# A change to a kernel

A Trainium2 kernel in raw Bass. Each change is traced through the code before it is run; then its result is given, and at the end why.

## The inputs

The reference program's inputs, by name, type and shape:

~~~text
x: float32 [16, 128, 256]
ctx_2048: float32 [16, 128, 256]
pos_BxS2: int32 [16, 128]
itok_BxS_4096_4607: int32 [16, 128]
L0_ffn_w1: float32 [1024, 256]
L0_ffn_w2: float32 [256, 1024]
L1_xattn_Wq: float32 [2048, 256]
L1_xattn_Wk: float32 [512, 256]
L1_xattn_Wv: float32 [512, 256]
L1_xattn_Wo: float32 [256, 2048]
L1_xattn_q_norm_w: float32 [128]
L1_xattn_k_norm_w: float32 [128]
L1_ffn_w1: float32 [704, 256]
L1_ffn_w2: float32 [704, 256]
L1_ffn_w3: float32 [256, 704]
~~~

## The kernel

This version passes the check below. Parts that the changes do not touch are left out, as marked.

~~~python
from contextlib import ExitStack
import concourse.bass as bass
from concourse import mybir
F32 = mybir.dt.float32
F16 = mybir.dt.float16
BF16 = mybir.dt.bfloat16
I32 = mybir.dt.int32
ALU = mybir.AluOpType
ACT = mybir.ActivationFunctionType
AX = mybir.AxisListType
P = 128
BATCHES = 16
D = 256
# ... lines 14 to 21 left out
    def __init__(self, i, per, off, total, before=0, first=0):
        self.i, self.per, self.off, self.total = i, per, off, total
        self.before, self.first = before, first
# ... lines 25 to 41 left out
def wait(eng, sem, value):
    if isinstance(value, Count):
        assert value.least > 0, (sem, value.least)
        eng.wait_ge(sem, value.value)
    elif value > 0:
        eng.wait_ge(sem, value)
def wait_alone(core, eng, *signals):
    assert all(value.least > 0 for _, value in signals if isinstance(value, Count)), signals
    signals = [(sem, eng.to_reg(value.value) if isinstance(value, Count) else value) for sem, value in signals]
    if any(not isinstance(value, int) for _, value in signals):
        eng.wait_ge(core.consts_ready, 1)
    for sem, value in signals:
        if not isinstance(value, int) or value > 0:
            eng.wait_ge(sem, value)
def units(eng, total, per, lag, body, before=0, peeled=None):
# ... lines 57 to 65 left out
class Core:
    def __init__(self, nc, ctx):
        self.nc, self.ctx = nc, ctx
        self.psum = ctx.enter_context(nc.psum_tensor("psum", [P, 8, 512], F32))
# ... lines 70 to 72 left out
        self.part_done = self.sem("part_done")
    def sb(self, name, shape, dt=F32):
        return self.ctx.enter_context(self.nc.sbuf_tensor(name, shape, dt))
    def local(self, name, shape, dt=F32):
        rows, *free = shape
        size = 1
        for n in free:
            size *= n
        words = -(-size * {F32: 4, I32: 4, F16: 2, BF16: 2}[dt] // 4)
        at, self.used = self.used, self.used + words
        assert self.used <= ARENA, (name, self.used)
        got = self.arena[0:rows, at:at + words]
        if dt != F32:
            got = got.bitcast(dt)
        names = " ".join(f"d{k}" for k in range(len(free)))
        if len(free) > 1:
            got = got.rearrange(f"p ({names}) -> p {names}", **{f"d{k}": n for k, n in enumerate(free)})
        return got
    def new_part(self):
        self.used = 0
    def sem(self, name):
        return self.ctx.enter_context(self.nc.semaphore(name))
    def bank(self, n, dt=F32):
        b = self.psum[:, n, :]
        return b if dt == F32 else b.bitcast(dt)
def end_part(core, n):
    def barrier(eng):
        eng.drain().then_inc(core.part_done, 1)
        eng.wait_ge(core.part_done, 5 * (n + 1))
    return barrier
def constants(core):
    c = core
    c.ident = c.sb("ident", [P, P])
    c.ident_h = c.sb("ident_h", [P, P], F16)
    c.ones_h = c.sb("ones_h", [P, P], F16)
    c.minus_off = c.sb("minus_off", [P, P], F16)
    c.same_head = c.sb("same_head", [P, P])
    c.low_half = c.sb("low_half", [P, 1])
    c.high_half = c.sb("high_half", [P, 1])
    c.minus_half = c.sb("minus_half", [P, 16])
    c.ones = c.sb("ones", [P, P])
    c.consts_ready = c.sem("consts_ready")
    step = c.sem("consts_step")
    def pool(eng):
        eng.memset(c.ident[:, :], 0.0).then_inc(step, 1)
        eng.memset(c.same_head[:, :], 1.0).then_inc(step, 1)
        eng.memset(c.minus_half[:, :], -0.5).then_inc(step, 1)
        eng.memset(c.ones[:, :], 1.0).then_inc(step, 1)
        eng.memset(c.ones_h[:, :], 1.0).then_inc(step, 1)
        eng.memset(c.minus_off[:, :], -OFFSET / P).then_inc(step, 1)
        eng.wait_ge(step, 6)
        eng.affine_select(out=c.ident[:, :], in_=c.ident[:, :], compare_op=ALU.not_equal, fill=1.0,
                          base=0, pattern=[[-1, P]], channel_multiplier=1).then_inc(step, 1)
        same = c.same_head[:, :].rearrange("p (h d) -> p h d", d=16)
        eng.affine_select(out=same, in_=same, compare_op=ALU.is_ge, fill=0.0, base=0,
                          pattern=[[-16, 8], [0, 16]], channel_multiplier=1).then_inc(step, 1)
        eng.wait_ge(step, 8)
        eng.affine_select(out=same, in_=same, compare_op=ALU.is_ge, fill=0.0, base=15,
                          pattern=[[16, 8], [0, 16]], channel_multiplier=-1).then_inc(step, 1)
        eng.wait_ge(step, 9)
        eng.tensor_copy(c.ident_h[:, :], c.ident[:, :]).then_inc(step, 1)
        even = c.same_head[:, :].rearrange("p (h d) -> p h d", d=32)
        eng.tensor_tensor(c.low_half[:, :], even[:, 0, 0:1], even[:, 1, 0:1], ALU.add).then_inc(step, 1)
        eng.wait_ge(step, 11)
        eng.tensor_tensor(c.high_half[:, :], even[:, 2, 0:1], even[:, 3, 0:1], ALU.add).then_inc(step, 1)
        eng.wait_ge(step, 12)
        eng.tensor_tensor(c.low_half[:, :], c.low_half[:, :], c.high_half[:, :], ALU.add).then_inc(step, 1)
        eng.wait_ge(step, 13)
        eng.tensor_scalar(c.high_half[:, :], c.low_half[:, :], -1.0, 1.0, ALU.mult, ALU.add)\
           .then_inc(c.consts_ready, 1)
    return pool
def part_a(core, x_in, ctx_in):
    c, nc = core, core.nc
    HEADS, HD = 8, 16
    TINY = 1e-24
# ... lines 148 to 156 stand in the diff
    eps = c.local("eps_a", [P, 1])
    log_var = c.local("log_var_a", [P, 1])
# ... lines 159 to 177 stand in the diff
    LEN_BANK, VT_BANK = c.bank(6), c.bank(7)
    UNITS = (0, 2, 1, 3)
    v_rows = lambda b: v_t[:, b % SLOTS, :, :, 0:HD]
    def values_of(b, k, h):
        m = k * HEADS // 2 + h // 2
        both = v_t[:, b % SLOTS, m, :, :].rearrange("p s d -> p (s d)")
        return both[:, 32 * (h % 2):32 * (h % 2) + 32]
    def batch(s, lag):
        b = s - lag
        return b if 0 <= b < BATCHES else None
    def sync(eng):
        def load(b):
            n = b % SLOTS
            wait(eng, S["unit"], b - SLOTS + 1)
            wait(eng, S["vt"], b - SLOTS + 1)
            eng.dma_start(c.x_rows[:, b, :], x_in[b, :, :]).then_inc(loaded[n], 16)
            eng.dma_start(yc[:, n, 1, :], ctx_in[b, :, :]).then_inc(loaded[n], 16)
        for b in range(AHEAD):
            load(b)
        for s in range(STEPS):
# ... lines 198 to 220 stand in the diff
        eng.memset(v_t[:, :, :, :, :], 0.0).then_inc(S["consts"], 1)
        eng.wait_ge(S["consts"], 2)
        eng.memset(ones_at[:, 0, 0:HD], 1.0).then_inc(S["consts"], 1)
        eng.memset(ones_at[:, 1, HD:2 * HD], 1.0).then_inc(S["consts"], 1)
        for s in range(STEPS):
            b = batch(s, ROWS)
            if b is not None:
                both = yc[:, b % SLOTS, :, :].rearrange("p a n -> p (a n)")
                eng.wait_ge(S["y"], b + 1)
                wait(eng, S["sums"], b - 1)
# ... lines 231 to 246 stand in the diff
            if b is not None:
                eng.wait_ge(S["ratio"], b + 1)
                eng.tensor_tensor(c.x_rows[:, b, :], c.x_rows[:, b, :], ratio[:, b % 2, :], ALU.add)\
                   .then_inc(S["out"], 1)
    def scalar(eng):
        eng.preload_act_table_set("natural_log_exp_and_others")
        eng.wait_ge(S["consts"], 1)
        def exponential(b, m):
            eng.wait_ge(S["scores"], 4 * b + m + 1)
            wait(eng, S["values"], 2 * (b - 1) + m // 2 + 1)
            eng.activation(probs[:, m, :, :, :].rearrange("p a b n -> p (a b n)"),
                           score_banks(m).rearrange("p a n -> p (a n)"), ACT.Exp, scale=5.0).then_inc(S["exps"], 1)
        for s in range(STEPS):
            main, ahead = batch(s, MAIN), batch(s, MAIN - 1)
            if main is not None:
                exponential(main, 2)
            b = batch(s, ROWS)
            if b is not None:
                eng.wait_ge(S["stats"], 2 * (b + 1))
                wait(eng, S["rstd"], 2 * b)
                eng.activation(log_var[:, :], mv[:, b % 2, 1:2], ACT.Ln, bias=eps[:, :]).then_inc(S["rstd"], 1)
                eng.wait_ge(S["rstd"], 2 * b + 1)
                wait(eng, S["y"], b)
                eng.activation(rstd[:, :], log_var[:, :], ACT.Exp, scale=-0.5).then_inc(S["rstd"], 1)
            if main is not None:
                exponential(main, 3)
            b = batch(s, UNIT)
            if b is not None:
                p = b % 2
                eng.wait_ge(S["clipped"], b + 1)
                eng.activation(length[:, p, :], length[:, p, :], ACT.Ln, scale=LIFT).then_inc(S["rlen"], 1)
                eng.wait_ge(S["rlen"], 2 * b + 1)
                eng.activation(LEN_BANK, length[:, p, :], ACT.Exp, scale=-0.5).then_inc(S["rlen"], 1)
            if ahead is not None:
# ... lines 281 to 287 stand in the diff
                b = done
                eng.wait_ge(S["values"], 2 * (b + 1))
                wait(eng, S["ratio"], b - 1)
                eng.reciprocal(inverse[:, b % 2, :], value_bank(b)[:, D:2 * D]).then_inc(S["inverse"], 1)
            if unit is not None:
                b = unit
                eng.wait_ge(S["sums"], b + 1)
                wait(eng, S["rlen"], 2 * (b - 1))
                eng.tensor_scalar(length[:, b % 2, :], LEN_BANK, TINY, None, ALU.max).then_inc(S["clipped"], 1)
            if done is not None:
                b = done
                eng.wait_ge(S["inverse"], b + 1)
                wait(eng, S["out"], b - 1)
                eng.tensor_tensor(ratio[:, b % 2, :], value_bank(b)[:, 0:D], inverse[:, b % 2, :], ALU.mult)\
                   .then_inc(S["ratio"], 1)
            b = batch(s, ROWS)
            if b is not None:
                eng.wait_ge(S["rstd"], 2 * (b + 1))
                wait(eng, S["unit"], b - SLOTS + 1)
                wait(eng, S["sq"], b - SLOTS + 1)
                eng.tensor_scalar(yc[:, b % SLOTS, 0, :], c.x_rows[:, b, :], mv[:, b % 2, 0:1], rstd[:, :],
                                  ALU.subtract, ALU.mult).then_inc(S["y"], 1)
            if unit is not None:
                b = unit
                eng.wait_ge(S["vt"], b + 1)
                wait(eng, S["values"], 2 * (b - SLOTS + 1))
                wait(eng, S["ctx"], 2 * (b - SLOTS + 1))
# ... lines 315 to 324 stand in the diff
                wait(eng, S["stats"], 2 * (b - 1))
                eng.bn_stats(stats[:, b % 2, :], c.x_rows[:, b, :]).then_inc(S["stats"], 1)
                eng.wait_ge(S["stats"], 2 * b + 1)
                wait(eng, S["y"], b - 1)
                wait(eng, S["rstd"], 2 * (b - 1))
                eng.bn_aggr(mv[:, b % 2, :], stats[:, b % 2, :]).then_inc(S["stats"], 1)
    def tensor(eng):
        eng.wait_ge(c.consts_ready, 1)
# ... lines 333 to 344 stand in the diff
            eng.wait_ge(S["exps"], 4 * b + 2 * half + 2)
            if half == 0:
                eng.wait_ge(S["v"], b + 1)
                wait(eng, S["ratio"], b - 1)
            for k in range(2):
                for kind in range(2):
                    for m in (2 * half, 2 * half + 1):
                        for j in range(2):
                            h = 4 * j + UNITS[m]
                            r = 32 * (h // 2)
                            w = values_of(b, k, h) if kind == 0 else ones_at[:, half, :]
                            mm = eng.matmul(value_bank(b)[r:r + 32, D * kind:D * kind + D], w, probs[:, m, j, k, :],
                                            start=(half == 0 and k == 0 and kind == 0), stop=(half == 1 and k == 1 and kind == 1))
            mm.then_inc(S["values"], 1)
        for s in range(STEPS):
            main, ahead, b = batch(s, MAIN), batch(s, MAIN - 1), batch(s, UNIT)
            if main is not None:
                scores(main, 2)
            if b is not None:
                n = b % SLOTS
                eng.wait_ge(loaded[n], 32 * (b // SLOTS + 1))
                wait(eng, S["v"], b)
                for k in range(2):
                    t = eng.transpose(VT_BANK[:, P * k:P * k + P], yc[:, n, 1, P * k:P * k + P], c.ident[:, :])
                t.then_inc(S["vt"], 1)
                eng.wait_ge(S["sq"], b + 1)
                wait(eng, S["unit"], b)
                eng.matmul(LEN_BANK, c.same_head[:, :], sq[:, b % 2, :], start=True, stop=True)\
                   .then_inc(S["sums"], 1)
            if main is not None:
                scores(main, 3)
                values(main, 0)
            if ahead is not None:
                scores(ahead, 0)
                scores(ahead, 1)
            if main is not None:
                values(main, 1)
    return sync, pool, scalar, vector, tensor
class Ternary:
    def __init__(self, core, name, dram, k):
        self.name, self.dram, self.k = name, dram, k
        self.outs, self.ins = dram.shape
        self.blocks, self.chunks = -(-self.outs // P), -(-self.ins // P)
        self.t = core.sb("t_" + name, [P, self.chunks, self.blocks * P], F16)
        self.colsum = core.sb("cs_" + name, [P, self.outs], F16)
        self.mean = None
def prepare_ternary(core, drams):
    c = core
    M = [Ternary(c, name, dram, k) for k, (name, dram) in enumerate(drams)]
    c.ternary = {m.name: m for m in M}
    colsum = c.local("colsum_w", [P, len(M)])
    c.w_mean = c.sb("w_mean", [P, len(M)])
    per = c.local("per_w", [P, len(M)])
    for m in M:
        m.mean = c.w_mean[:, m.k:m.k + 1]
    raw = [c.local("raw_" + m.name, [P, m.blocks, m.ins]) for m in M]
    q = [c.local("q_" + m.name, [P, m.blocks, m.ins], F16) for m in M]
    loaded = [c.sem(f"w_loaded{m.k}") for m in M]
    S = {n: c.sem("w_" + n) for n in ("padded", "sums", "total", "mean", "per", "scaled", "clipped", "quant",
                                      "turned", "evicted", "summed", "colsum")}
    GROUPS = [(m, k, range(a, min(a + 8, m.blocks))) for m in M for k in range(m.chunks)
              for a in range(0, m.blocks, 8)]
    BANKS = 3
    PIECES = [(m, a, min(a + 512, m.outs)) for m in M for a in range(0, m.outs, 512)]
    FINISHED = {m.name: max(n for n, g in enumerate(GROUPS) if g[0] is m) + 1 for m in M}
# ... lines 410 to 418 left out
    def pool(eng):
        for m, r in zip(M, raw):
            eng.wait_ge(S["per"], m.k + 1)
            arrived(eng, m)
            eng.tensor_scalar(r[:, :, :], r[:, :, :], per[:, m.k:m.k + 1], ROUND, ALU.mult, ALU.add)\
               .then_inc(S["scaled"], 1)
    def vector(eng):
# ... lines 426 to 429 left out
        for m, r in zip(M, raw):
            arrived(eng, m)
            eng.tensor_reduce(colsum[:, m.k:m.k + 1], r[:, :, :], AX.XY, ALU.add, apply_absolute_value=True)\
               .then_inc(S["sums"], 1)
        eng.wait_ge(S["total"], 1)
        for m in M:
            eng.tensor_scalar(m.mean, c.bank(7)[:, m.k:m.k + 1], 1.0 / (m.outs * m.ins), 1e-5, ALU.mult, ALU.max)\
# ... lines 437 to 440 left out
        for m, r in zip(M, raw):
            eng.wait_ge(S["scaled"], m.k + 1)
            eng.tensor_scalar(r[:, :, :], r[:, :, :], ROUND - 1.0, ROUND + 1.0, ALU.max, ALU.min)\
               .then_inc(S["clipped"], 1)
        for n, (m, k, blocks) in enumerate(GROUPS):
            w = min(P, m.ins - k * P)
            eng.wait_ge(S["turned"], n + 1)
            eng.tensor_copy(m.t[0:w, k, blocks[0] * P:(blocks[-1] + 1) * P],
                            c.bank(n % BANKS, F16)[0:w, 0:len(blocks) * P]).then_inc(S["evicted"], 1)
    def scalar(eng):
        for m, r, t in zip(M, raw, q):
            eng.wait_ge(S["clipped"], m.k + 1)
            eng.activation(t[:, :, :], r[:, :, :], ACT.Copy, bias=-ROUND).then_inc(S["quant"], 1)
        for n, (m, a, z) in enumerate(PIECES):
            eng.wait_ge(S["summed"], n + 1)
            eng.activation(m.colsum[:, a:z], c.bank(n % BANKS)[:, 0:z - a], ACT.Copy).then_inc(S["colsum"], 1)
    def tensor(eng):
        eng.wait_ge(c.consts_ready, 1)
        eng.wait_ge(S["sums"], len(M))
        eng.matmul(c.bank(7)[:, 0:len(M)], c.ones[:, :], colsum[:, :], start=True, stop=True)\
           .then_inc(S["total"], 1)
        for n, (m, k, blocks) in enumerate(GROUPS):
# ... lines 463 to 466 left out
            for j, blk in enumerate(blocks):
                t = eng.transpose(c.bank(n % BANKS, F16)[0:w, P * j:P * j + P], q[m.k][:, blk, k * P:k * P + w],
                                  c.ident_h[:, :])
            t.then_inc(S["turned"], 1)
        for n, (m, a, z) in enumerate(PIECES):
# ... lines 472 to 474 left out
            for k in range(m.chunks):
                w = min(P, m.ins - k * P)
                mm = eng.matmul(c.bank(n % BANKS)[:, 0:z - a], c.ones_h[0:w, :], m.t[0:w, k, a:z],
                                start=(k == 0), stop=(k == m.chunks - 1))
            mm.then_inc(S["summed"], 1)
    return sync, pool, scalar, vector, tensor
def ffn_signals(c):
    S = {n: c.sem(f"ffn_{n}") for n in (
        "guards", "stats", "mean", "yc", "mx1", "mx2", "g", "inv", "a", "am", "ram", "mul", "dq", "q1", "q2",
        "wide", "gelu", "act", "ss2", "narrow", "out")}
    c.ffn_reached = {**{n: 0 for n in S}, "turned": 0, **{("turned2", p): 0 for p in range(3)}}
    turned1 = [c.sem(f"ffn_turned1{p}") for p in range(2)]
    turned2 = [c.sem(f"ffn_turned2{p}") for p in range(3)]
    return S, turned1, turned2, c.sem("ffn_kept")
def part_ffn(core, name, up, gate, down, x_dram):
# ... lines 490 to 496 left out
    ROWS, SMALL, INNER, DOWN, LAST = 1, 2, 4, 9, 10
    STEPS = N + LAST
    SLOTS = 6
    yc = c.local("yc_" + name, [P, 2, D])
# ... lines 501 to 503 left out
    q1 = c.local("q1_" + name, [P, 2, D], F16)
    q2 = c.local("q2_" + name, [P, 2, CHUNKS2 * P], F16)
    q1_t = c.local("q1t_" + name, [P, 2, 2, P], F16)
    q2_t = c.local("q2t_" + name, [P, 3, CHUNKS2, P], F16)
    stats = c.local("stats_" + name, [P, 2, 6])
    mv = c.local("mv_" + name, [P, SLOTS, 2])
    minus_mean = c.local("mm_" + name, [P, SLOTS, 1])
    small = {n: c.local(f"{n}_{name}", [P, SLOTS, 2]) for n in ("v", "g", "inv", "mx", "a", "am", "ram", "mul", "dq")}
    dq_gate = c.local("dqg_" + name, [P, SLOTS, 1])
    worth = c.local("worth_" + name, [P, 3])
    guard = c.local("guard_" + name, [P, 2, 2])
    S, turned1, turned2, kept = c.ffn_signals
# ... lines 516 to 519 left out
    c.ffn_reached = {n: base[n] + by for n, by in (
        ("guards", 2 + 3 if gate is None else 3 + 4 + (CHUNKS2 * P > WIDE)), ("turned", 16 * (N // 2)),
        *((("turned2", p), 16 * len(range(p, N, 3))) for p in range(3)),
        ("stats", N), ("mean", 3 * N), ("yc", N), ("mx1", N), ("mx2", N), ("q1", N), ("q2", N), ("wide", N),
# ... lines 524 to 526 left out
    HALF = WIDE // 2
    down_bank = lambda t: c.bank(t % 2)[:, 0:D]
# ... lines 529 to 537 left out
    def pair(s, lag):
# ... lines 539 to 542 left out
        return j % SLOTS, slice(0 if first else 1, 2 if second else 1)
    def pairs_before(s, lag):
        return sum(pair(n, lag) is not None for n in range(s))
    def sync(eng):
        for s in range(STEPS + 1):
# ... lines 548 to 559 left out
            t = tile(s, LAST)
# ... lines 561 to 565 left out
    def pool(eng):
        if gate is None:
            eng.memset(guard[:, 0, 0:1], 1e-24 / D * LN_EPS).then_inc(S["guards"], 1)
# ... lines 569 to 577 left out
        for s in range(STEPS + 1):
            at = pair(s, ROWS)
            if at:
                slot, cols = at
                eng.wait_ge(S["g"], base["g"] + pairs_before(s, ROWS) + 1)
# ... lines 583 to 585 left out
            if t is not None:
# ... lines 587 to 589 left out
                eng.tensor_scalar(q1[:, t % 2, :], yc[:, t % 2, :], small["mul"][:, t % SLOTS, 0:1], OFFSET,
                                  ALU.mult, ALU.add).then_inc(S["q1"], 1)
            t = tile(s, SMALL + K)
            if t is not None:
# ... lines 594 to 596 left out
                eng.tensor_scalar(q2[:, t % 2, 0:WIDE], act2[:, t % 4, :], small["mul"][:, (t + K) % SLOTS, 1:2], OFFSET,
                                  ALU.mult, ALU.add).then_inc(S["q2"], 1)
    def scalar(eng):
        def centre(t):
# ... lines 601 to 604 left out
            eng.activation(yc[:, t % 2, :], c.x_rows[:, t, :], ACT.Identity, bias=minus_mean[:, t % SLOTS, :])\
               .then_inc(S["yc"], 1)
        def square(t):
            eng.wait_ge(S["act"], base["act"] + t + 1)
            eng.wait_ge(S["ss2"], base["ss2"] + t)
            eng.activation(junk[:, :], act2[:, t % 4, :], ACT.Square, scale=WIDE**-0.5,
                           accum_out=small["v"][:, (t + K) % SLOTS, 1:2]).then_inc(S["ss2"], 1)
        for s in range(STEPS + 1):
            if gate is not None:
                if tile(s, INNER + 1) is not None:
                    square(tile(s, INNER + 1))
                if tile(s, ROWS) is not None:
                    centre(tile(s, ROWS))
            t = tile(s, INNER)
            if t is not None:
                eng.wait_ge(S["wide"], base["wide"] + t + 1)
                if gate is None:
                    eng.wait_ge(S["dq"], base["dq"] + t + 1)
                    eng.activation(act1[:, t % 2, :], up_view(t), ACT.Gelu, scale=small["dq"][:, t % SLOTS, 0:1])\
# ... lines 624 to 630 left out
                else:
# ... lines 632 to 634 left out
                    eng.activation(act1[:, t % 2, :], gate_view(t), ACT.Silu, scale=dq_gate[:, t % SLOTS, :])\
                       .then_inc(S["gelu"], 1)
    def vector(eng):
        means = [up.mean, down.mean] + ([gate.mean] if gate is not None else [])
        for n, m in enumerate(means):
            eng.tensor_copy(worth[:, n:n + 1], m).then_inc(S["guards"], 1)
        eng.wait_ge(S["guards"], base["guards"] + len(means) + (3 if gate is None else 4) + (CHUNKS2 * P > WIDE))
        def largest(k, t):
            slot = t % SLOTS if k == 1 else (t + K) % SLOTS
            src = yc[:, t % 2, :] if k == 1 else act2[:, t % 4, :]
            eng.tensor_reduce(small["mx"][:, slot, k - 1:k], src, AX.X, ALU.max, apply_absolute_value=True)\
               .then_inc(S[f"mx{k}"], 1)
        dq_done = 0
        for s in range(STEPS + 1):
            at = pair(s, ROWS)
            if at:
                slot, cols = at
                if tile(s, ROWS) is not None:
                    eng.wait_ge(S["mean"], base["mean"] + 3 * tile(s, ROWS) + 2)
                if tile(s, ROWS + K) is not None:
                    eng.wait_ge(S["ss2"], base["ss2"] + tile(s, ROWS + K) + 1)
# ... lines 656 to 658 left out
                else:
                    eng.tensor_tensor(small["a"][:, slot, cols], small["v"][:, slot, cols], guard[:, 1, cols], ALU.mult)\
                       .then_inc(S["a"], 1)
                    eng.wait_ge(S["a"], base["a"] + pairs_before(s, ROWS) + 1 + pairs_before(s, SMALL))
# ... lines 663 to 666 left out
            if now:
# ... lines 668 to 673 left out
                eng.tensor_tensor(small["a"][:, slot, cols], small["mx"][:, slot, cols], small["inv"][:, slot, cols],
                                  ALU.mult).then_inc(S["a"], 1)
            t = tile(s, LAST)
            if t is not None:
                eng.wait_ge(S["narrow"], base["narrow"] + t + 1)
                eng.wait_ge(S["dq"], base["dq"] + t + K + 1 + (0 if gate is None else min(t + K + 1, N)))
                eng.scalar_tensor_tensor(c.x_rows[:, t, :], down_bank(t), small["dq"][:, (t + K) % SLOTS, 1:2],
                                         c.x_rows[:, t, :], ALU.mult, ALU.add).then_inc(S["out"], 1)
            if now:
                eng.wait_ge(S["a"], base["a"] + number + (pairs_before(s + 1, ROWS) if gate is not None else 0))
                eng.tensor_scalar(small["am"][:, slot, cols], small["a"][:, slot, cols], 1e-5, 1.0 / 127.0,
                                  ALU.max, ALU.mult).then_inc(S["am"], 1)
            t = tile(s, 0)
            if t is not None:
                eng.bn_stats(stats[:, t % 2, :], c.x_rows[:, t, :]).then_inc(S["stats"], 1)
# ... lines 689 to 691 left out
            if t is not None:
                eng.wait_ge(S["stats"], base["stats"] + t + 1)
                eng.bn_aggr(mv[:, t % SLOTS, :], stats[:, t % 2, :]).then_inc(S["mean"], 1)
            if now:
                eng.wait_ge(S["ram"], base["ram"] + number)
                eng.tensor_tensor(small["mul"][:, slot, cols], small["inv"][:, slot, cols], small["ram"][:, slot, cols],
                                  ALU.mult).then_inc(S["mul"], 1)
            if t is not None:
                eng.wait_ge(S["mean"], base["mean"] + 3 * t + 1)
                eng.tensor_copy(small["v"][:, t % SLOTS, 0:1], mv[:, t % SLOTS, 1:2]).then_inc(S["mean"], 1)
                eng.tensor_scalar(minus_mean[:, t % SLOTS, :], mv[:, t % SLOTS, 0:1], -1.0, None, ALU.mult)\
                   .then_inc(S["mean"], 1)
            if now:
                done = 0
                if tile(s, SMALL) is not None and gate is not None:
                    eng.tensor_tensor(dq_gate[:, slot, :], small["am"][:, slot, 0:1], worth[:, 2:3], ALU.mult)\
                       .then_inc(S["dq"], 1)
                eng.tensor_tensor(small["dq"][:, slot, cols], small["am"][:, slot, cols], worth[:, cols], ALU.mult)\
                   .then_inc(S["dq"], 1)
            t = tile(s, ROWS)
            if t is not None:
                if gate is None:
                    if t >= 2:
                        eng.wait_ge(S["q1"], base["q1"] + t - 1)
                    eng.tensor_scalar(yc[:, t % 2, :], c.x_rows[:, t, :], minus_mean[:, t % SLOTS, :], None, ALU.add)\
                       .then_inc(S["yc"], 1)
# ... lines 718 to 721 left out
            if t is not None:
                eng.wait_ge(S["yc"], base["yc"] + t + 1)
                largest(1, t)
            t3 = tile(s, INNER)
            if gate is not None and t3 is not None:
# ... lines 727 to 731 left out
                eng.scalar_tensor_tensor(act2[:, t3 % 4, :], up_view(t3), small["dq"][:, t3 % SLOTS, 0:1],
                                         act1[:, t3 % 2, :], ALU.mult, ALU.mult).then_inc(S["act"], 1)
# ... lines 734 to 736 left out
    def tensor(eng):
        for s in range(STEPS + 1):
            t = tile(s, INNER)
            if t is not None:
# ... lines 741 to 744 left out
                for w in (up, gate):
# ... lines 746 to 748 left out
                    while a < WIDE:
# ... lines 750 to 754 left out
                        for k in range(2):
                            mm = eng.matmul(to, q1_t[:, t % 2, k, :], w.t[:, k, a:z], start=False, stop=(k == 1))
                        at += z - a
                        a = z
                mm.then_inc(S["wide"], 1)
            t = tile(s, DOWN)
            if t is not None:
# ... lines 762 to 765 left out
                for k in range(CHUNKS2):
                    w = min(P, down.ins - k * P)
                    mm = eng.matmul(down_bank(t), q2_t[0:w, t % 3, k, :], down.t[0:w, k, 0:D], start=False,
                                    stop=(k == CHUNKS2 - 1))
                mm.then_inc(S["narrow"], 1)
    return sync, pool, scalar, vector, tensor
HEADS, KV_HEADS, HEAD_DIM = 16, 4, 128
SHARE = HEADS // KV_HEADS
HALF = HEAD_DIM // 2
W_SCALE = 64.0
def prepare_attention(core, wq, wk, wv, wo, q_norm, k_norm, pos_ctx, pos_x, inv_freq):
    c = core
    c.wq_t = c.sb("wq_t", [P, 2, 2, HEADS * HEAD_DIM], F16)
    c.wkv_t = c.sb("wkv_t", [P, 2, 2, KV_HEADS, 2, HEAD_DIM], F16)
    c.wo_t = c.sb("wo_t", [P, 2, HEADS, D], F16)
# ... lines 781 to 784 left out
    wkv_raw = c.local("raw_wkv", [P, 2048]).rearrange("p (b n) -> p b n", n=D)
    wo_raw = c.ctx_t[:, :, :, :].rearrange("p b s n -> p (b s n)").bitcast(F32).rearrange("p (b n) -> p b n", b=2)
    rows = c.local("rows_w", [1, 2 * HEAD_DIM + HALF])
# ... lines 788 to 794 left out
    loaded = {n: c.sem("p_loaded_" + n) for n in ("wq", "wk", "wo", "rows", "pos")}
    S = {n: c.sem("p_" + n) for n in ("turned", "high", "low", "rows", "posf", "post", "postc", "freq", "trig",
                                      "norms", "angle", "abs")}
    BANKS = 4
    GROUPS = []
    for k in range(2):
        for a in range(0, HEADS, 4):
# ... lines 802 to 806 left out
    for r in range(2):
        for a in range(0, HEADS, 4):
# ... lines 809 to 813 left out
    def sync_tables(eng):
        eng.dma_start(pos_i[0:BATCHES, :], pos_ctx).then_inc(loaded["pos"], 16)
        eng.dma_start(pos_i[BATCHES:2 * BATCHES, :], pos_x).then_inc(loaded["pos"], 16)
        for n, w in enumerate((q_norm, k_norm)):
            eng.dma_start(rows[:, HEAD_DIM * n:HEAD_DIM * n + HEAD_DIM], w.rearrange("(a n) -> a n", a=1))\
               .then_inc(loaded["rows"], 16)
        eng.dma_start(rows[:, 2 * HEAD_DIM:], inv_freq).then_inc(loaded["rows"], 16)
    def sync_weights(eng):
        eng.dma_start(wq_raw, wq.rearrange("(b p) n -> p b n", p=P)).then_inc(loaded["wq"], 16)
        for n, w in enumerate((wk, wv)):
# ... lines 824 to 828 left out
    def scalar_tables(eng):
# ... lines 830 to 833 left out
        for kind in range(2):
            part = slice(BATCHES * kind, BATCHES * kind + BATCHES)
            eng.activation(c.trig[:, :, 2 * kind + 1, :], angle[:, part, :], ACT.Sin)
            eng.activation(c.trig[:, :, 2 * kind, :], turns[:, part, :], ACT.Sin, scale=-1.0, bias=half_pi[:, :])
    def scalar_weights(eng):
        for n, (w, _, to) in enumerate(GROUPS):
            eng.wait_ge(S["turned"], n + 1)
            eng.activation(to[0], shaped(n), ACT.Copy, scale=W_SCALE).then_inc(S["high"], 1)
    def vector_tables(eng):
# ... lines 843 to 846 left out
        eng.wait_ge(S["rows"], 1)
        wide = c.bank(5)[:, 0:2 * HEAD_DIM + HALF]
        eng.tensor_copy(freq[:, :], wide[:, 2 * HEAD_DIM:]).then_inc(S["freq"], 1)
        eng.tensor_scalar(c.norm_cos[:, 0, :], wide[:, 0:HEAD_DIM], HEAD_DIM**-0.5, None, ALU.mult)\
# ... lines 851 to 854 left out
        eng.tensor_scalar(c.norm_sin[:, :, HALF:], c.norm_cos[:, :, HALF:], -1.0, None, ALU.mult)\
# ... lines 856 to 859 left out
        eng.tensor_tensor(angle, pos_t[:, :].unsqueeze(2).broadcast_to([P, J, HALF]),
                          freq[:, :].unsqueeze(1).broadcast_to([P, J, HALF]), ALU.mult).then_inc(S["angle"], 1)
        eng.wait_ge(S["angle"], 1)
        eng.tensor_scalar(turns, angle, 0.15915494309189535, ROUND, ALU.mult, ALU.add).then_inc(S["angle"], 1)
        eng.wait_ge(S["angle"], 2)
        eng.tensor_scalar(turns, turns, ROUND, None, ALU.subtract).then_inc(S["angle"], 1)
        high, middle = 6.28125, 0.00193023681640625
        low = 6.283185307179586 - high - middle
        for n, part in enumerate((high, middle, low)):
            eng.wait_ge(S["angle"], 3 + n)
            eng.scalar_tensor_tensor(angle, turns, -part, angle, ALU.mult, ALU.add).then_inc(S["angle"], 1)
        eng.wait_ge(S["angle"], 6)
        eng.tensor_scalar(angle, angle, 3.1415925, -3.1415925, ALU.min, ALU.max).then_inc(S["angle"], 2)
    def vector_weights(eng):
        for n, (w, _, to) in enumerate(GROUPS):
            eng.wait_ge(S["high"], n + 1)
            eng.scalar_tensor_tensor(to[1], shaped(n), W_SCALE, to[0], ALU.mult, ALU.subtract).then_inc(S["low"], 1)
    def tensor_tables(eng):
# ... lines 878 to 881 left out
        eng.wait_ge(loaded["rows"], 48)
        eng.matmul(c.bank(5)[:, 0:2 * HEAD_DIM + HALF], c.ones[0:1, :], rows[:, :], start=True, stop=True)\
           .then_inc(S["rows"], 1)
    def tensor_weights(eng):
# ... lines 886 to 888 left out
        for n, (w, blocks, _) in enumerate(GROUPS):
            eng.wait_ge(loaded[w], NEEDS[w])
            if n >= BANKS:
                eng.wait_ge(S["low"], n - BANKS + 1)
            for j, blk in enumerate(blocks):
# ... lines 894 to 897 left out
def prepare(core, ternary, attention):
    core.x_rows = core.sb("x_rows", [P, BATCHES, D])
    core.ctx_t = core.sb("ctx_t", [P, BATCHES, 2, 2 * P], F16)
# ... lines 901 to 909 left out
def part_c(core):
    c = core
    GROUPS = KV_HEADS
    TOTAL = BATCHES * GROUPS
    KEYS = 2 * P
    QK = 2 * SHARE * P + 2 * KEYS
    ROWS, HALVES, PROJ, QK_TURN, SCORE, PROBS, LOWS, ATTEND, OUT = 1, 2, 4, 5, 6, 7, 8, 9, 10
    LAST = OUT + GROUPS
# ... lines 918 to 920 left out
    y_t = c.local("yt_c", [P, 2, 2, 2, P], F16)
    qk_t = c.local("qkt_c", [P, 2, QK // P, P], F16)
    p_t = c.local("pt_c", [P, 2, 2, SHARE, 2, P], F16)
    stats = c.local("stats_c", [P, 6])
    mv = c.local("mv_c", [P, 2])
    log_var = c.local("log_var_c", [P, 1])
    rstd = c.local("rstd_c", [P, 1])
    y = c.local("y_c", [P, D])
    y_hl = c.local("yhl_c", [P, 2, D], F16)
    turn = {"q": c.local("qturn_c", [P, 2, 2, HEAD_DIM]), "k": c.local("kturn_c", [P, 2, 2, 2, HEAD_DIM])}
    junk = c.local("junk_c", [P, 6, HEAD_DIM])
    sums = c.local("sums_c", [P, 2, 6])
# ... lines 933 to 939 left out
    qk_hl = c.local("qkhl_c", [P, 2, QK], F16)
    v = c.local("v_c", [P, 8, 2, 2, HEAD_DIM], F16)
# ... lines 942 to 946 left out
    p_hl = c.local("phl_c", [P, 2, 2, SHARE, KEYS], F16)
    a_t = c.local("at_c", [P, 2, 2, SHARE * P], F16)
    Q_BANK, KV_BANK = c.bank(0), c.bank(1)
    kv_view = KV_BANK.rearrange("p (r s d) -> p r s d", r=2, s=2)
    s_banks = lambda u: c.psum[:, 2 + 2 * (u % 2):4 + 2 * (u % 2), :].rearrange("p b (h k) -> p (b h) k", k=KEYS)
    A_BANK, O_BANK = c.bank(6), c.bank(7)[:, 0:D]
# ... lines 953 to 958 left out
    S = {n: c.sem("c_" + n) for n in (
        "eps", "stats", "rstd", "y", "y_hi", "y_lo", "tables", "q", "kv", "ss_k", "ss_q", "r", "q_cs", "q_rot", "k_cs",
        "k_rot", "v_hi", "v_lo", "q_hi", "q_lo", "k_hi", "k_lo", "scores", "top", "bias", "exps", "share", "p_hi",
        "p_lo", "attn", "a_hi", "a_lo", "o", "out")}
    y_turned = [c.sem(f"c_y_turned{p}") for p in range(2)]
    qk_turned = [c.sem(f"c_qk_turned{p}") for p in range(2)]
    p_turned = [c.sem(f"c_p_turned{p}") for p in range(2)]
    def unit(s, lag):
        u = s - lag
        return u if 0 <= u < TOTAL else None
    def batch(s, lag):
        u = s - lag
        return u // GROUPS if 0 <= u < TOTAL and u % GROUPS == 0 else None
    def sync(eng):
        def probs_turn(u, half):
            eng.dma_start_transpose(p_t[:, u % 2, half, :, :, :].rearrange("p h k r -> p (h k) r"),
                                    p_hl[:, u % 2, half, :, :].rearrange("p h k -> p (h k)"))\
               .then_inc(p_turned[u % 2], 16)
        for s in range(STEPS):
            u = unit(s, LOWS)
# ... lines 979 to 981 left out
            u = unit(s, QK_TURN)
            if u is not None:
                eng.wait_ge(S["q_lo"], u + 1)
                eng.wait_ge(S["k_lo"], u + 1)
                wait(eng, S["scores"], u - 1)
                eng.dma_start_transpose(qk_t[:, u % 2, :, :], qk_hl[:, u % 2, :]).then_inc(qk_turned[u % 2], 16)
            b = batch(s, HALVES)
# ... lines 989 to 993 left out
            u = unit(s, PROBS)
# ... lines 995 to 998 left out
    def pool(eng):
# ... lines 1000 to 1004 left out
        for s in range(STEPS):
            u = unit(s, PROJ)
# ... lines 1007 to 1014 left out
            if s < TOTAL and s % GROUPS:
# ... lines 1016 to 1020 left out
                last = eng.tensor_tensor(
                    to.rearrange("p t (s f) -> p t s f", s=2),
                    c.trig[:, b, 2 * row:2 * row + 2, :].unsqueeze(2).broadcast_to([P, 2, 2, HALF]),
                    c.norm[:, n, :, :].rearrange("p t (s f) -> p t s f", s=2), ALU.mult)
                if s % GROUPS == GROUPS - 1:
                    last.then_inc(S["tables"], 1)
            b = batch(s, HALVES)
            if b is not None:
# ... lines 1029 to 1033 left out
                eng.tensor_tensor(y_hl[:, 1, :], y[:, :], y_hl[:, 0, :], ALU.subtract).then_inc(S["y_lo"], 1)
            if u is not None:
                eng.wait_ge(S["q_hi"], u + 1)
                wait(eng, S["bias"], u - (SCORE - PROJ) + 1)
                eng.tensor_tensor(q_hl(u, 1), flat(q_rot[:, :, :]), q_hl(u, 0), ALU.subtract).then_inc(S["q_lo"], 1)
# ... lines 1039 to 1045 left out
                eng.tensor_tensor(k_hl(u, 1), flat(k_rot[:, :, :]), k_hl(u, 0), ALU.subtract).then_inc(S["k_lo"], 1)
    def scalar(eng):
# ... lines 1048 to 1054 left out
        for s in range(STEPS):
            u = unit(s, OUT)
# ... lines 1057 to 1060 left out
            u = unit(s, PROBS)
# ... lines 1062 to 1070 left out
            u = unit(s, PROJ)
            if u is not None:
# ... lines 1073 to 1075 left out
                for h in range(SHARE):
                    last = eng.activation(junk[:, h, :], Q_BANK[:, P * h:P * h + P], ACT.Square,
                                          accum_out=sums[:, u % 2, h:h + 1])
# ... lines 1079 to 1081 left out
                for n in range(2):
                    last = eng.activation(junk[:, SHARE + n, :], kv_view[:, n, 0, :], ACT.Square,
                                          accum_out=sums[:, u % 2, SHARE + n:SHARE + n + 1])
# ... lines 1085 to 1090 left out
                eng.activation(log_ms[:, :], sums[:, u % 2, :], ACT.Ln, scale=1.0 / HEAD_DIM, bias=eps[:, 1:2])\
                   .then_inc(S["r"], 1)
            b = batch(s, ROWS)
            if b is not None:
                eng.wait_ge(S["stats"], 2 * (b + 1))
                wait(eng, S["rstd"], 2 * b)
                eng.activation(log_var[:, :], mv[:, 1:2], ACT.Ln, bias=eps[:, 0:1]).then_inc(S["rstd"], 1)
                eng.wait_ge(S["rstd"], 2 * b + 1)
                wait(eng, S["y"], b)
                eng.activation(rstd[:, :], log_var[:, :], ACT.Exp, scale=-0.5).then_inc(S["rstd"], 1)
            score = unit(s, SCORE)
# ... lines 1102 to 1105 left out
            u = unit(s, PROJ)
# ... lines 1107 to 1114 left out
    def vector(eng):
        def lows(u, half):
            eng.wait_ge(S["p_hi"], 2 * u + half + 1)
            for h in range(2 * half, 2 * half + 2):
                last = eng.scalar_tensor_tensor(p_hl[:, u % 2, 1, h, :], s_banks(u)[:, h, :],
                                                share[:, u % 2, h:h + 1], p_hl[:, u % 2, 0, h, :],
                                                ALU.mult, ALU.subtract)
            last.then_inc(S["p_lo"], 1)
        for s in range(STEPS + 1):
            probs, proj, score, attend = unit(s, PROBS), unit(s, PROJ), unit(s, SCORE), unit(s, OUT)
            if probs is not None:
                u = probs
                eng.wait_ge(S["exps"], u + 1)
                eng.tensor_scalar(part[:, u % 2, :], total[:, u % 2, :], 1.0 / P_SCALE, None, ALU.mult)\
# ... lines 1129 to 1131 left out
            if proj is not None:
# ... lines 1133 to 1136 left out
                eng.tensor_tensor(
                    q_cs[:, :, :, :],
                    Q_BANK.rearrange("p (h d) -> p h d", h=SHARE).unsqueeze(1).broadcast_to([P, 2, SHARE, HEAD_DIM]),
                    turn["q"][:, b % 2, :, :].unsqueeze(2).broadcast_to([P, 2, SHARE, HEAD_DIM]), ALU.mult)\
                   .then_inc(S["q_cs"], 1)
            if attend is not None:
                u = attend
                eng.wait_ge(S["a_hi"], u + 1)
                eng.scalar_tensor_tensor(a_t[:, u % 2, 1, :], A_BANK, A_SCALE, a_t[:, u % 2, 0, :], ALU.mult,
                                         ALU.subtract).then_inc(S["a_lo"], 1)
            if probs is not None:
                lows(probs, 0)
            b = batch(s, LAST)
            if b is not None:
                eng.wait_ge(S["o"], GROUPS * (b + 1))
                eng.scalar_tensor_tensor(c.x_rows[:, b, :], O_BANK, 1.0 / (W_SCALE * W_SCALE * P_SCALE * A_SCALE),
                                         c.x_rows[:, b, :], ALU.mult, ALU.add).then_inc(S["out"], 1)
            if score is not None:
                u = score
                eng.wait_ge(S["scores"], u + 1)
# ... lines 1157 to 1161 left out
                eng.scalar_tensor_tensor(bias[:, u % 2, :], top[:, u % 2, :], -1.0, r_q(u), ALU.mult, ALU.mult)\
# ... lines 1163 to 1165 left out
            if proj is not None:
# ... lines 1167 to 1170 left out
                for n in range(2):
                    last = eng.scalar_tensor_tensor(
                        k_cs[:, :, n, :], kv_view[:, n, 0, :].unsqueeze(1).broadcast_to([P, 2, HEAD_DIM]), r_k(u, n),
                        turn["k"][:, b % 2, :, n, :], ALU.mult, ALU.mult)
                last.then_inc(S["k_cs"], 1)
                eng.tensor_tensor(v[:, u % 8, 1, :, :], kv_view[:, :, 1, :], v[:, u % 8, 0, :, :], ALU.subtract)\
                   .then_inc(S["v_lo"], 1)
            b = batch(s, 0)
            if b is not None:
                wait(eng, S["stats"], 2 * b)
                eng.bn_stats(stats[:, :], c.x_rows[:, b, :]).then_inc(S["stats"], 1)
                eng.wait_ge(S["stats"], 2 * b + 1)
                wait(eng, S["y"], b)
                wait(eng, S["rstd"], 2 * b)
                eng.bn_aggr(mv[:, :], stats[:, :]).then_inc(S["stats"], 1)
            b = batch(s, ROWS)
            if b is not None:
                eng.wait_ge(S["rstd"], 2 * (b + 1))
                wait(eng, S["y_lo"], b)
                eng.tensor_scalar(y[:, :], c.x_rows[:, b, :], mv[:, 0:1], rstd[:, :], ALU.subtract, ALU.mult)\
                   .then_inc(S["y"], 1)
    PASSES = ((0, 0), (0, 1), (1, 0))
    def tensor(eng):
        for s in range(STEPS):
            u = unit(s, PROJ)
            if u is not None:
# ... lines 1197 to 1201 left out
                for k in range(2):
                    for x, w in PASSES:
                        mm = eng.matmul(Q_BANK, y_t[:, b % 2, x, k, :],
# ... lines 1205 to 1207 left out
                mm.then_inc(S["q"], 1)
                wait(eng, S["v_lo"], u)
                for row in range(2):
                    n = 0
                    for k in range(2):
                        for x, w in PASSES:
                            x_t = y_t[:, b % 2, x, k, :] if row else c.ctx_t[:, b, x, P * k:P * k + P]
                            mm = eng.matmul(KV_BANK[:, KEYS * row:KEYS * row + KEYS], x_t,
# ... lines 1216 to 1218 left out
                mm.then_inc(S["kv"], 1)
            u = unit(s, SCORE)
            if u is not None:
                eng.wait_ge(qk_turned[u % 2], 16 * (u // 2 + 1))
                wait(eng, S["p_lo"], 2 * (u - 1))
                for h in range(SHARE):
                    for n, (q, k) in enumerate(PASSES):
                        mm = eng.matmul(s_banks(u)[:, h, :], q_head(u, q, h), k_keys(u, k), start=(n == 0), stop=(n == 2))
                mm.then_inc(S["scores"], 1)
            u = unit(s, ATTEND)
            if u is not None:
# ... lines 1230 to 1233 left out
                for k in range(2):
                    for x, w in PASSES:
                        mm = eng.matmul(A_BANK, v[:, u % 8, x, k, :], p_t[:, u % 2, w, :, k, :],
                                        start=(n == 0), stop=(n == 5))
                        n += 1
                mm.then_inc(S["attn"], 1)
            u = unit(s, OUT)
            if u is not None:
# ... lines 1242 to 1245 left out
                for h in range(SHARE):
                    for n, (a, w) in enumerate(PASSES):
                        mm = eng.matmul(O_BANK, a_t[:, u % 2, a, P * h:P * h + P], c.wo_t[:, w, SHARE * g + h, :],
                                        start=(g == 0 and h == 0 and n == 0),
                                        stop=(g == GROUPS - 1 and h == SHARE - 1 and n == 2))
                mm.then_inc(S["o"], 1)
    return sync, pool, scalar, vector, tensor
def program(nc, x, ctx_in, pos_ctx, pos_x, b_w1, b_w2, wq, wk, wv, wo, q_norm, k_norm, d_w1, d_w2, d_w3,
            inv_freq, out):
    with ExitStack() as ctx:
        core = Core(nc, ctx)
# ... lines 1257 to 1266 left out
        for n, make in enumerate(makers):
            core.new_part()
            parts.append((make(), end_part(core, n)))
        block = ctx.enter_context(nc.Block())
# ... lines 1271 to 1300 left out
def kernel(**inputs):
# ... lines 1302 to 1308 left out
    args = [nc.dram_tensor("in_" + name, a.shape, mybir.dt.from_np(a.dtype), kind="ExternalInput").ap()
            for name, a in arrays.items()]
    out = nc.dram_tensor("out_x", (BATCHES, P, D), F32, kind="ExternalOutput").ap()
# ... lines 1312 to 1314 left out
~~~

## The check

Each version is built for the chip and then run in the instruction-level simulator with its race detector on. The run must end, and the outputs must be finite and agree with the reference within bounds. A version can fail by a data race, a semaphore race, a deadlock, NaN or inf, wrong values, a read of memory that it has not written, or a refusal by the build. The simulator fills memory that was never written with NaN and refuses most reads of bytes that still belong to an earlier tile.

## Change 1, to the kernel above

~~~diff
--- before.py
+++ after.py
@@ -148,9 +148,8 @@
     LIFT = 2.0**20
     SLOTS = 4
     AHEAD = 2
-    ROWS, UNIT, MAIN, LAST = 1, 2, 5, 6
+    ROWS, UNIT, MAIN, LAST = 1, 2, 4, 5
     STEPS = BATCHES + LAST + 1
-    split_dram = nc.dram_tensor("split_scratch", [2, HEADS, 4, HD, 2 * D], F16, kind="Internal").ap()
     yc = c.local("yc_a", [P, SLOTS, 2, D])
     stats = c.local("stats_a", [P, 2, 6])
     mv = c.local("mv_a", [P, 2, 2])
@@ -159,19 +158,17 @@
     rstd = c.local("rstd_a", [P, 1])
     sq = c.local("sq_a", [P, 2, 2 * D])
     length = c.local("length_a", [P, 2, 2 * D])
-    unit_rows = c.local("unit_a", [P, 2, 2 * D])
-    halves = c.local("halves_a", [P, 2, 2, 2 * D], F16)
-    stack = c.local("stack_a", [P, 2, 2, 4, D], F16)
+    q_unit = c.local("q_unit_a", [P, 2, D])
+    k_unit = c.local("k_unit_a", [P, 2, 2, D])
+    of_parity = c.local("of_parity_a", [P, 2])
     v_t = c.local("v_t", [P, SLOTS, 8, 2, 48])
     ones_at = c.local("ones_at_a", [P, 2, 2 * HD])
     probs = c.local("probs_a", [P, 4, 2, 2, D])
     inverse = c.local("inverse_a", [P, 2, D])
     ratio = c.local("ratio_a", [P, 2, D])
     loaded = [c.sem(f"a_loaded{n}") for n in range(SLOTS)]
-    stored = [c.sem(f"a_stored{n}") for n in range(2)]
-    stacked = [c.sem(f"a_stacked{n}") for n in range(2)]
     S = {n: c.sem("a_" + n) for n in (
-        "consts", "stats", "rstd", "y", "sq", "vt", "v", "ctx", "sums", "clipped", "rlen", "unit", "high", "low",
+        "consts", "stats", "rstd", "y", "sq", "vt", "v", "ctx", "sums", "clipped", "rlen", "unit", "parity",
         "scores", "exps", "values", "inverse", "ratio", "out")}
     score_banks = lambda m: c.psum[:, 2 * (m % 2):2 * (m % 2) + 2, :]
     value_bank = lambda b: c.bank(4 + b % 2)
@@ -198,23 +195,6 @@
             b = batch(s, -AHEAD)
             if b is not None:
                 load(b)
-            b = batch(s, UNIT)
-            if b is not None:
-                p = b % 2
-                eng.wait_ge(S["high"], b + 1)
-                wait(eng, stacked[p], 64 * (b // 2))
-                eng.dma_start(split_dram[p, :, 0, :, 0:D], halves[:, p, 0, 0:D]).then_inc(stored[p], 16)
-                eng.dma_start(split_dram[p, :, 2, :, :], halves[:, p, 0, :]).then_inc(stored[p], 16)
-                eng.dma_start(split_dram[p, :, 3, :, D:2 * D], halves[:, p, 0, D:2 * D]).then_inc(stored[p], 16)
-                eng.wait_ge(S["low"], b + 1)
-                eng.dma_start(split_dram[p, :, 1, :, :], halves[:, p, 1, :]).then_inc(stored[p], 16)
-                eng.wait_ge(stored[p], 64 * (b // 2 + 1))
-                wait(eng, S["scores"], 4 * (b - 1))
-                for j in range(2):
-                    for n in range(2):
-                        src = split_dram[p, 4 * j:4 * j + 4, n:n + 3, :, D * n:D * n + D]
-                        eng.dma_start(stack[64 * j:64 * j + 3 * HD, p, n, :, :],
-                                      src.rearrange("h s d n -> (s d) h n")).then_inc(stacked[p], 16)
     def pool(eng):
         eng.memset(eps[:, :], LN_EPS).then_inc(S["consts"], 1)
         eng.memset(ones_at[:, :, :], 0.0).then_inc(S["consts"], 1)
@@ -231,16 +211,9 @@
                 eng.tensor_tensor(sq[:, b % 2, :], both, both, ALU.mult).then_inc(S["sq"], 1)
             b = batch(s, UNIT)
             if b is not None:
-                p = b % 2
                 to = lambda x: c.ctx_t[:, b, x, :].rearrange("p (m s d) -> p m s d", s=2, d=HD)
                 eng.wait_ge(S["v"], b + 1)
                 eng.tensor_copy(to(0), v_rows(b)).then_inc(S["ctx"], 1)
-                eng.wait_ge(S["unit"], b + 1)
-                wait(eng, stored[p], 64 * (b // 2))
-                eng.tensor_copy(halves[:, p, 0, :], unit_rows[:, p, :]).then_inc(S["high"], 1)
-                eng.wait_ge(S["high"], b + 1)
-                eng.tensor_tensor(halves[:, p, 1, :], unit_rows[:, p, :], halves[:, p, 0, :], ALU.subtract)\
-                   .then_inc(S["low"], 1)
                 eng.wait_ge(S["ctx"], 2 * b + 1)
                 eng.tensor_tensor(to(1), v_rows(b), to(0), ALU.subtract).then_inc(S["ctx"], 1)
             b = batch(s, LAST)
@@ -281,7 +254,10 @@
                 exponential(ahead, 0)
                 exponential(ahead, 1)
     def vector(eng):
-        eng.wait_ge(S["consts"], 3)
+        for e, half in enumerate((c.low_half, c.high_half)):
+            eng.tensor_scalar(of_parity[:, e:e + 1], half[:, :], LIFT**0.5, None, ALU.mult).then_inc(S["parity"], 1)
+        eng.wait_ge(S["parity"], 2)
+        eng.wait_ge(S["consts"], 5)
         for s in range(STEPS):
             done, unit = batch(s, LAST), batch(s, UNIT)
             if done is not None:
@@ -315,10 +291,12 @@
                 eng.tensor_copy(v_rows(b), VT_BANK[:, 0:D].rearrange("p (m s d) -> p m s d", s=2, d=HD))\
                    .then_inc(S["v"], 1)
                 eng.wait_ge(S["rlen"], 2 * (b + 1))
-                wait(eng, S["low"], b - 1)
-                eng.scalar_tensor_tensor(unit_rows[:, b % 2, :], LEN_BANK, LIFT**0.5,
-                                         yc[:, b % SLOTS, :, :].rearrange("p a n -> p (a n)"), ALU.mult, ALU.mult)\
-                   .then_inc(S["unit"], 1)
+                wait(eng, S["scores"], 4 * (b - 1))
+                for e in range(2):
+                    eng.scalar_tensor_tensor(k_unit[:, b % 2, e, :], LEN_BANK[:, D:2 * D], of_parity[:, e:e + 1],
+                                             yc[:, b % SLOTS, 1, :], ALU.mult, ALU.mult)
+                eng.scalar_tensor_tensor(q_unit[:, b % 2, :], LEN_BANK[:, 0:D], LIFT**0.5, yc[:, b % SLOTS, 0, :],
+                                         ALU.mult, ALU.mult).then_inc(S["unit"], 1)
             b = batch(s, 0)
             if b is not None:
                 eng.wait_ge(loaded[b % SLOTS], 32 * (b // SLOTS + 1))
@@ -333,12 +311,14 @@
         eng.wait_ge(S["consts"], 5)
         def scores(b, m):
             if m == 0:
-                eng.wait_ge(stacked[b % 2], 64 * (b // 2 + 1))
+                eng.wait_ge(S["unit"], b + 1)
             wait(eng, S["exps"], 4 * b + m - 1)
             for k in range(2):
                 for j in range(2):
-                    rows = stack[64 * j:64 * j + 3 * HD, b % 2, :, UNITS[m], :]
-                    mm = eng.matmul(score_banks(m)[:, j, D * k:D * k + D], rows[:, 1, P * k:P * k + P], rows[:, 0, :],
+                    h = 4 * j + UNITS[m]
+                    r = 32 * (h // 2)
+                    mm = eng.matmul(score_banks(m)[:, j, D * k:D * k + D],
+                                    k_unit[r:r + 32, b % 2, h % 2, P * k:P * k + P], q_unit[r:r + 32, b % 2, :],
                                     start=True, stop=True)
             mm.then_inc(S["scores"], 1)
         def values(b, half):
~~~

### Trace

1. Hunks in order.
 - Constants: MAIN and LAST go from 5, 6 to 4, 5, so `STEPS` is 16 + 5 + 1 = 22. The DRAM scratch `split_dram` goes.
 - Buffers: `unit_rows`, `halves` and `stack` go; `q_unit` [P,2,256], `k_unit` [P,2,2,256] and `of_parity` [P,2] come, all F32. Semaphores `stored`, `stacked`, `high`, `low` go; `parity` comes.
 - sync: the store and re-load through DRAM goes.
 - pool: the fp16 halves go; the ctx copies stay.
 - vector head: two `of_parity` writes, a wait on `parity` 2, and `consts` 3 becomes 5.
 - vector unit: one instruction becomes three; the wait on `low` becomes a wait on `scores` 4*(b-1).
 - tensor scores: K = 48 fp16 rows become K = 32 fp32 rows; the wait is `unit` b+1.

2. Space and names. Removed words per partition: 1024 + 1024 + 2048 = 4096. Added: 512 + 1024 + 2 = 1538. The arena use shrinks. Every wait on `high`, `low`, `stored` and `stacked` shown in part_a belongs to removed lines, and `unit` keeps its increment.

3. Who writes `low_half` before vector reads it? The new `eng.tensor_scalar(of_parity[:, e:e + 1], half[:, :], ...)` precedes every wait of part_a's vector, and part_a's vector never names `consts_ready`. The writer is Pool in `constants`. The list of makers is left out. However, `wo_raw` in prepare_attention lies in `c.ctx_t`, which part_a's pool fills and part_c's tensor reads. Preparation after part_a would overwrite that data, so preparation must be an earlier part. Each part ends with `eng.drain().then_inc(core.part_done, 1)` and `eng.wait_ge(core.part_done, 5 * (n + 1))` on all engines. Preparation's tensor itself waits for `consts_ready`, whose increment is on the `high_half` write. By Pool's waits on `step`, `low_half` is complete before that. A tensor drain then passes this on to vector through the barrier. The exact placement of the constants is unseen, but this chain orders the read.

4. Values of the masks. `same_head[p, col]` is 1 when p//16 equals col//16. The view with d=32 takes columns 0, 32, 64, 96, thus heads 0, 2, 4, 6. The sum `low_half` is 1 on rows of even heads, and `high_half` is 1 - low. Multiplied by `LIFT**0.5`, column e of `of_parity` keeps the heads of parity e. The vector waits `parity` 2 before use.

5. `consts` 5: pool's increments are eps, ones_at, v_t and two ones_at pieces, five in all. Pool reaches the fifth after only its own wait on 2, so vector's wait is met.

6. Are the three unit instructions legal and complete? `LEN_BANK[:, D:2 * D]` is the only PSUM tensor input; `of_parity` is a [P,1] pointer scalar; `yc` is in SBUF; output is SBUF fp32. All start at partition 0, so VectorE's hazard of two SBUF inputs in different quadrants does not arise. Only the third increments `unit`, yet that frees `yc` and LEN_BANK and publishes both k slices. The Trainium skill's VectorE material describes a strict FIFO with a pipeline flush after each op, so the earlier two have completed when the third does. The three read nothing that another of them writes.

7. Score algebra. h=5 gives r=64, h%2=1: rows 64 to 95 hold heads 4 and 5, and `k_unit[..., 1, ...]` is zero on head 4. The product over 32 rows is head 5's alone. Output is [128 keys, 256 queries], as `rows[:, 1]` by `rows[:, 0]` was. Head index 4*j + UNITS[m] matches the old rows. The old three stacked terms were hi·lo, lo·hi and hi·hi, so fp32 operands give the same quantity with no less precision. Scale is LIFT**0.5 on each side, as formerly. The zeros multiply finite yc and a LEN value bounded by TINY, so no NaN arises.

8. Row tiles and banks. The Trainium skill's PSUM page warns that matmuls of different row tiles must not write one bank together. Bank is 2*(m%2)+j. m=0: h=0, 4, r=0, 64, banks 0, 1. m=1: h=2, 6, r=32, 96, banks 2, 3. m=2: h=1, 5, r=0, 64, banks 0, 1. m=3: h=3, 7, r=32, 96, banks 2, 3. Each bank always gets one row tile, so the order in UNITS closes this. The two k halves use columns 0:256 and 256:512, and each is a whole group with start=True; clearing bits harms no open sum. Start partitions 0, 32, 64, 96 are legal tile rows. Both operands sit at the same r.

9. Slot reuse of q_unit and k_unit. At b=2 vector waits scores 4: all of batch 0, which used slot 0. At b=15 it waits 56, batches 0 to 13. Reads of batch b wait `unit` b+1. Both directions are ordered.

10. Can that new wait close a cycle? Take s=8: unit=6, main=4, ahead=5, done=3.
 - Vector waits scores 20, which `scores(4, 3)` supplies in tensor's step 8.
 - Tensor before it: scores(4,2) needs exps 17; loads; v 6; sq 7; unit 6. These are vector's step 7, pool's step 7, and scalar's end of step 7. scores(4,3) needs exps 18, also from scalar's step 7. None needs vector's unit 6.
 - Scalar's step 8: exp(4,2) needs scores 19 and values 8 (step 7); ROWS needs stats of batch 7 (vector step 7); exp(4,3) needs scores 20; then UNIT needs clipped 7, which vector makes after sums 7. Sums comes before scores(4,3) on tensor.
 - Vector: values 8, sums 7, rstd 16, vt 7, rlen 14, scores 20: all reachable.

11. Rest of step 8 on tensor: values(4,0) needs v 5 and ratio 3; scores(5,0) needs unit 6 (step 7) and exps 19; scores(5,1) needs exps 20; values(4,1) needs exps 20. Scalar's exp(5,0) needs values 9 from values(4,0), which comes earlier. No cycle.

12. First trips: s=3 has ahead=0: scores(0,0) needs unit 1, made by vector at s=2. s=4 has main=0. At s=2 the scores wait is zero or negative, so `wait` skips it. Last: s=21 has done=15, needing values 32 from values(15,1) at s=19 + ... main=15 is step 19, so step 20 already has done=15; step 21 is empty. The stated step 21 is thus corrected to step 20.

13. Other reuse under the shorter lag. v_t: vector waits values 2*(b-3). value_bank: tensor waits ratio b-1, covering batch b-2. yc loads wait `unit` b-3, and unit follows sums, which follows sq, so pool's read of yc is covered. LEN_BANK: sums waits unit b before overwriting. ctx: pool's second op waits ctx 2b+1.

14. Weighing: no fault found. The riskiest new access is vector's read of `low_half` and `high_half`, closed by the part barrier as far as the printed lines show; the overwritten k_unit slots are closed by `wait(eng, S["scores"], 4 * (b - 1))`. The forecast is a pass, with the residual doubt on the left-out order of parts.

Verdict before the run: it passes the check (chance of passing: 87 in 100).

### Result

The version passed the check.

## Why change 1 passed

A near version failed with a semaphore race:

~~~text
SemaphoreRace: Pool (I-1013) waits for semaphore $141 a_consts >= 2, which can be met by DVE (I-6007) (incremented it to 1), Pool (I-1009) (incremented it to 2) and also by DVE (I-6007) (incremented it to 1), DVE (I-6008) (incremented it to 5): on hardware the wait may pass after either.
~~~

From that version to this one:

~~~diff
--- before.py
+++ after.py
@@ -169,5 +169,5 @@
     loaded = [c.sem(f"a_loaded{n}") for n in range(SLOTS)]
     S = {n: c.sem("a_" + n) for n in (
-        "consts", "stats", "rstd", "y", "sq", "vt", "v", "ctx", "sums", "clipped", "rlen", "unit",
+        "consts", "stats", "rstd", "y", "sq", "vt", "v", "ctx", "sums", "clipped", "rlen", "unit", "parity",
         "scores", "exps", "values", "inverse", "ratio", "out")}
     score_banks = lambda m: c.psum[:, 2 * (m % 2):2 * (m % 2) + 2, :]
@@ -224,5 +224,5 @@
     def scalar(eng):
         eng.preload_act_table_set("natural_log_exp_and_others")
-        eng.wait_ge(S["consts"], 7)
+        eng.wait_ge(S["consts"], 1)
         def exponential(b, m):
             eng.wait_ge(S["scores"], 4 * b + m + 1)
@@ -256,6 +256,7 @@
     def vector(eng):
         for e, half in enumerate((c.low_half, c.high_half)):
-            eng.tensor_scalar(of_parity[:, e:e + 1], half[:, :], LIFT**0.5, None, ALU.mult).then_inc(S["consts"], 1)
-        eng.wait_ge(S["consts"], 7)
+            eng.tensor_scalar(of_parity[:, e:e + 1], half[:, :], LIFT**0.5, None, ALU.mult).then_inc(S["parity"], 1)
+        eng.wait_ge(S["parity"], 2)
+        eng.wait_ge(S["consts"], 5)
         for s in range(STEPS):
             done, unit = batch(s, LAST), batch(s, UNIT)
@@ -308,5 +309,5 @@
     def tensor(eng):
         eng.wait_ge(c.consts_ready, 1)
-        eng.wait_ge(S["consts"], 7)
+        eng.wait_ge(S["consts"], 5)
         def scores(b, m):
             if m == 0:
~~~

The easiest place to break was the start-up order around `a_consts`. The new `of_parity` writes run on vector while Pool is still filling `eps`, `ones_at` and `v_t`. Pool's `eng.wait_ge(S["consts"], 2)` must mean that its own `eps` and `ones_at` memsets are done, since the next memsets put 1.0 into parts of `ones_at`.

In this version only Pool increments `consts`, five times. Vector counts its own two writes on `parity`. The value 2 therefore comes only from Pool's first increments, and `eng.wait_ge(S["parity"], 2)` only from vector.

The near version put vector's two increments on `consts`. The message names the result: Pool I-1013 waits for 2, which DVE I-6007 with Pool I-1009 can meet, and so can DVE I-6007 with DVE I-6008. The wait then no longer says which memsets are complete. The differing lines are the `.then_inc` target, the new name `parity`, vector's waits, and the `consts` waits of scalar (7 to 1) and tensor (7 to 5).

The deciding rule behind the message: an increment that a wait did not count, but that can stand in for one that it counted, must be ordered after the wait or after the increments that it counted, and vector's two increments on `consts` were ordered after neither. The scores path holds by `wait(eng, S["scores"], 4 * (b - 1))` before the unit slots are overwritten and `eng.wait_ge(S["unit"], b + 1)` before they are read.

On a chip. No chip run of this version is shown, and a pass in the simulator leaves that open.

The trace in hindsight. The forecast was right. Steps 4 and 5 bear on it: `parity` waited at 2, and five `consts` increments, all Pool's. Neither asked why vector needs a separate semaphore, so the near version's race went unnamed.

Step 12 first says "s=21 has done=15"; with LAST = 5 it is s=20, as the step corrects.

Step 6 gives a weak reason in "pipeline flush after each op, so the earlier two have completed": the VectorE page calls that flush a start-to-start gap, not a data-visibility fence. Its conclusion is not shown false: tensor reads `k_unit` after waiting only on the third instruction's `unit`, and the run found no race.

Step 3 rested on the left-out order of parts; the simulator found no race there, which settles it for that run only. The slot, bank and cycle counts of steps 8 to 11 recount correctly.

To carry over. When a change adds increments from a second engine to a semaphore that an engine already waits on at a partial count, list which increments can meet each wait; give the new producer its own semaphore if one of its increments is not counted by a wait, can stand in for one that the wait counts, and is ordered neither after that wait nor after the increments that the wait counts.
